# A change to a kernel

A Trainium2 kernel in raw Bass. Each change is traced through the code before it is run; then its result is given, and at the end why.

## The kernel

This version passes the check below. Parts that the changes do not touch are left out, as marked.

~~~python
import math
from collections import namedtuple
from contextlib import ExitStack
import concourse.bass as bass
from concourse import mybir
ALU = mybir.AluOpType
ACT = mybir.ActivationFunctionType
AX = mybir.AxisListType
F32 = mybir.dt.float32
F32R = mybir.dt.float32r
I32 = mybir.dt.int32
BF16 = mybir.dt.bfloat16
P = 128
BANK = 512
HALF = 64
# ... lines 16 to 24 left out
        self.slot, self.nth, self.uses = dict(slot_of), {}, {}
        for unit, slot in slot_of:
# ... lines 27 to 30 left out
        self.eng, self.sem, self.per, self.n = eng, sem, per_step, 0
    def step(self, at):
        self.at, self.n = at, 0
# ... lines 34 to 43 left out
def counter(b, g, steps, ahead=0):
# ... lines 45 to 50 left out
def f32(ap):
    return ap.bitcast(F32)
Engines = namedtuple("Engines", "sync gpsimd tensor scalar vector")
Place = namedtuple("Place", "bank filled nth_filled drained nth_drained free nth_free")
class Map:
    def __init__(self, nc, stage, at):
        self.nc, self.stage, self.at = nc, stage, at
    def __call__(self, name, shape, dt=F32):
        t = self.nc.alloc_sbuf_tensor_at(self.stage + "_" + name, shape, dt, offset=self.at)
        self.at = -(-(self.at + (2 if dt is BF16 else 4) * math.prod(shape[1:])) // 32) * 32
# ... lines 61 to 63 left out
def make_identity(pool, ident, made):
    pool.memset(ident[:, :], 0.0).then_inc(made, 1)
    pool.wait_ge(made, 1)
    pool.affine_select(out=ident[:, :], in_=ident[:, :], compare_op=ALU.not_equal, fill=1.0, base=0,
                       pattern=[[-1, P]], channel_multiplier=1).then_inc(made, 1)
def self_attention(nc, ctx, at, psum, shared, x, norm_w, Wq, Wkv, Wo, q_gamma, k_gamma, acc, x1, ff_weights, ff_sum, ff_mean, ff_scale):
    B, N, DM = x.shape
    H, D = q_gamma.shape
    HG = H // GROUPS
    NP = HG // 2
    GC = HG * D
    KC = DM // P
    R = N // 2
# ... lines 77 to 85 left out
    assert all(w.shape[1] == WN for w in ff_flat) and WN % B == 0
    assert GC == BANK and D == HALF and R <= P and NP == 4
    def steps(order):
        return [(name.rstrip("+"), name.count("+")) for name in order.split()]
    def sem(name):
        return ctx.enter_context(nc.semaphore("sa_" + name))
    bank = {"P0": psum["P0"], "P1": psum["P1"], "P2": psum["T"], "SA": psum["SA"][:, 0:BANK], "SB": psum["SA"][:, BANK:2 * BANK],
            "O0": psum["SB"][:, 0:BANK], "O1": psum["SB"][:, BANK:2 * BANK]}
# ... lines 94 to 99 left out
    ident, zero = shared
# ... lines 101 to 103 left out
    w_hi = [in_held(f"w_hi{i}", [P, KC, GC], F32R) for i in range(3)]
    w_lo = [in_held(f"w_lo{i}", [P, KC, GC], F32R) for i in range(3)]
    stage = in_early("stage", [P, 2, KC, GC])
    ff_in = in_early("ff_in", [P, NW, WC])
    xin = in_early("xin", [R, 2, DM])
    x_sq = in_early("x_sq", [R, 2, DM])
    sq = in_early("sq", [R, 4, DM])
    xt_hi = in_early("xt_hi", [P, KC, N], F32R)
    xt_lo = in_early("xt_lo", [P, KC, N], F32R)
    qs = in_early("qs", [R, 2, GC])
    ks = in_early("ks", [R, 2, GC])
    assert in_early.at <= at["late"]
# ... lines 116 to 119 left out
    q_hi = in_late("q_hi", [P, NP, N], F32R)
    q_lo = in_late("q_lo", [P, NP, N], F32R)
    k_hi = in_late("k_hi", [P, NP, N], F32R)
    k_lo = in_late("k_lo", [P, NP, N], F32R)
    v_hi = in_late("v_hi", [R, 2, NP, VP], F32R)
    v_lo = in_late("v_lo", [R, 2, NP, VP], F32R)
    w_hi.append(in_late("w_hi3", [P, KC, GC], F32R))
    w_lo.append(in_late("w_lo3", [P, KC, GC], F32R))
    o_hi = in_late("o_hi", [P, NP, N], F32R)
    o_lo = in_late("o_lo", [P, NP, N], F32R)
    in_late.at = max(in_late.at, at["rows"])
    y = in_late("y", [R, 2, DM])
    assert in_late.at <= at["rows_end"]
    res = in_late("res", [R, 2, DM])
    sums = in_late("sums", [P, 2, N])
# ... lines 135 to 137 left out
    wnorm = in_late("wnorm", [P, KC])
    gam = in_late("gam", [P, 2, H // 2])
    ss = in_late("ss", [R, 2])
    guard = in_late("guard", [R, 2])
    rq = in_late("rq", [R, 2, HN])
    stats = in_late("stats", [R, 2, 6])
    mv = in_late("mv", [R, 2, 2])
    rs = in_late("rs", [R, 2])
    assert in_late.at <= at["small"]
    UNITS = """XT0 XT1 Q0 K0 Q1 K1 V0 T0 V1 T1 T2 T3""".split()
    units = [(u, f"P{i % 3}") for i, u in enumerate(UNITS)]
    units += [(f"S{h}", ("SA", "SB")[h % 2]) for h in range(HG)]
    units += [(u, f"O{i % 2}") for i, u in enumerate([f"O{p}" for p in range(NP)] + ["Y0", "Y1"])]
    plan = Banks(units)
    slot = plan.slot
    def pair_view(t, c):
        v = t[:, c, :, :]
        return bass.AP(t, v.offset, [v.ap[0], (VP, NP), (2 * D, 2), (1, D)])
    def ps(u):
        return bank[slot[u]]
    filled = {s: sem(f"filled_{s}") for s in bank}
    drained = {s: sem(f"drained_{s}") for s in bank}
    made = sem("made")
    consts = sem("consts")
    gam_ready = sem("gam_ready")
    pads = sem("pads")
    w_in = [sem("w_in0"), sem("w_in1")]
    w_hi_done = sem("w_hi_done")
    w_done = sem("w_done")
    x_in = sem("x_in")
    res_in = sem("res_in")
    ss_done = sem("ss_done")
    rows_done = sem("rows_done")
    xt_hi_done = sem("xt_hi_done")
    sq_done = sem("sq_done")
    reduced = [sem("reduced0"), sem("reduced1")]
    norm_own = [sem("norm_own0"), sem("norm_own1")]
    front_scaled = sem("front_scaled")
    v_hi_done = sem("v_hi_done")
# ... lines 177 to 195 left out
    LAST_USES = ["Q1", "K1", "V1"]
    assert [u for u in UNITS if u in LAST_USES] == LAST_USES
    def weights_after(order):
        return {name: i for i, name in enumerate([name for name, n in order if name in LAST_USES])}
# ... lines 200 to 210 left out
    def drained_count(u, at):
        return at(plan.uses[slot[u]], plan.nth[u] + 2)
    def free_count(u, at):
        return at(plan.uses[slot[u]], plan.nth[u] + 1)
    def step_before(u, at):
        return at(plan.uses[slot[u]], 1)
    def sync(sp):
        sp.dma_start(wnorm[:, :], norm_w.rearrange("(k p) -> p k", p=P), allow_slow_non_contiguous=True).then_inc(consts, 16)
        for t, gamma in enumerate((q_gamma, k_gamma)):
            sp.dma_start(gam[:, t, :], gamma.rearrange("(p t) d -> (t d) p", t=2),
                         allow_slow_non_contiguous=True).then_inc(consts, 16)
        def load_weights(g, which):
            c0 = g * GC
            blocks = [Wq[:, c0:c0 + GC], Wkv[:, c0:c0 + GC], Wkv[:, H * D + c0:H * D + c0 + GC], Wo[c0:c0 + GC, :]]
            for i in which:
# ... lines 226 to 228 left out
                sp.dma_start(stage[:, n % 2], blocks[i].rearrange("(k p) n -> p k n", p=P)).then_inc(w_in[n % 2], 16)
        def load_rows(src, before):
            if before:
                sp.wait_ge(filled[slot["XT1"]], filled_count("XT1", before))
                sp.wait_ge(ss_done, before(2, 2))
            sp.dma_start(xin[:, :, :], src.rearrange("(c r) n -> r c n", r=R)).then_inc(x_in, 16)
        def row(t, b):
            return t[bass.ds(b, 1)].rearrange("o s n -> (o s) n")
        def load_feed_forward(b, before):
            if before:
                sp.wait_ge(ff_added, before(NW, NW))
            for m in range(NW):
                sp.dma_start(ff_in[:, m, :], ff_flat[m][:, bass.ds(b * WC + (WC if before else 0), WC)]).then_inc(ff_loaded[m], 16)
# ... lines 242 to 249 left out
        def store(g, b):
# ... lines 251 to 253 left out
            else:
                sp.wait_ge(drained[slot["Y1"]], drained_count("Y1", at))
# ... lines 256 to 275 left out
    def gpsimd(pool):
        make_identity(pool, ident, made)
        pool.memset(zero[:, :], 0.0).then_inc(made, 1)
        pool.memset(ones[:, :], 1.0).then_inc(made, 1)
        pool.wait_ge(made, 4)
        for t, value in ((v_hi, 1.0), (v_lo, 0.0)):
            pool.memset(t[:, :, :, D:2 * D].bitcast(F32), value).then_inc(pads, 1)
        ORDER = steps("""P1 P2 P3 B0 P4 P5 P6 P7 B1 B2 B3 P0+""")
        def split_weights(h, at):
            pool.wait_ge(p_hi_done, at(HG, h + 1))
            pool.tensor_tensor(p_lo[:, h % NB, :], pr[:, h % NB, :], f32(p_hi[:, h % NB, :]), ALU.subtract).then_inc(p_split, 1)
        def split_output(p, at):
            pool.wait_ge(drained[slot[f"O{p}"]], drained_count(f"O{p}", at))
            if p == 0:
                pool.wait_ge(drained[slot["Y1"]], step_before("Y1", at))
            pool.tensor_tensor(o_hi[:, p, :], o32[:, p % 2, :], zero[:, 0:1].to_broadcast([P, N]), ALU.add).then_inc(o_hi_done, 1)
            pool.wait_ge(o_hi_done, at(NP, p + 1))
            pool.tensor_tensor(o_lo[:, p, :], o32[:, p % 2, :], f32(o_hi[:, p, :]), ALU.subtract).then_inc(o_split, 1)
# ... lines 294 to 298 left out
        def step(b, g):
            batches = batches_of(b, g)
            for name, n in ORDER:
                if batches[n]:
                    do(name, batches[n][1])
        for b in range(-AHEAD, 0):
            step(b, 0)
        for g in range(GROUPS):
            with pool.Fori(0, looped(g)) as b:
                step(b, g)
            for b in range(looped(g), B if g + 1 < GROUPS else B - 1):
                step(b, g)
        return lambda name: do(name, counter(B - 1, GROUPS - 1, B))
# ... lines 312 to 325 stand in the diff
                for t in range(2):
                    if slot[f"XT{t}"] != slot[u]:
                        pe.wait_ge(drained[slot[f"XT{t}"]], drained_count(f"XT{t}", at))
            pe.wait_ge(drained[slot[u]], free_count(u, at))
            passes = [(xs, ws, k) for k in range(KC) for xs, ws in ((xt_hi, w_hi), (xt_hi, w_lo), (xt_lo, w_hi))]
            for n, (xs, ws, k) in enumerate(passes):
# ... lines 332 to 351 stand in the diff
                pe.wait_ge(drained[slot[u]], free_count(u, at))
            pe.wait_ge(drained[slot[f"T{p}"]], drained_count(f"T{p}", at))
            products = ((k_hi, q_hi), (k_hi, q_lo), (k_lo, q_hi))
            for c in range(2):
                for n, (kt, qt) in enumerate(products):
                    for odd, u in enumerate(heads):
                        of = slice(HALF * odd, HALF * odd + HALF)
                        mm = pe.matmul(ps(u)[0:R, c * N:c * N + N], kt[of, p, c * R:c * R + R], qt[of, p, :],
                                       start=(n == 0), stop=(n == len(products) - 1))
                        if c == 1 and n == len(products) - 1:
                            mm.then_inc(filled[slot[u]], 1)
        def values(h, at):
            u = f"O{h // 2}"
            if h % 2 == 0:
                pe.wait_ge(drained[slot[u]], free_count(u, at))
            if h == 0:
                for s in {slot[t]: t for t in ("V0", "V1")}.values():
                    pe.wait_ge(drained[slot[s]], drained_count(s, at))
# ... lines 370 to 372 left out
            for n, (vs, pp, c) in enumerate(passes):
                mm = pe.matmul(ps(u)[:, (h % 2) * N:(h % 2) * N + N], vs[:, c, h // 2, at_v:at_v + P],
                               pp[:, h % NB, c * N:c * N + N], start=(n == 0), stop=(n == len(passes) - 1))
            if h % 2:
                mm.then_inc(filled[slot[u]], 1)
            else:
                mm.then_inc(even_done, 1)
        def project_out(c, at):
            u = f"Y{c}"
            pe.wait_ge(drained[slot[u]], free_count(u, at))
            passes = [(os, ws, p) for p in range(NP) for os, ws in ((o_hi, w_hi), (o_hi, w_lo), (o_lo, w_hi))]
            for n, (os, ws, p) in enumerate(passes):
                if c == 0 and n % 3 == 0:
                    pe.wait_ge(o_split, at(NP, p + 1))
# ... lines 387 to 398 stand in the diff
                project(name, at)
            elif name[0] == "S":
                scores(int(name[1]), at)
            elif name[0] == "O":
                values(int(name[1]), at)
            else:
                project_out(int(name[1]), at)
        def step(b, g):
            batches = batches_of(b, g)
            for name, n in ORDER:
                if batches[n]:
                    if name in WEIGHTS_FOR and isinstance(b, int) and (b + n) % B == 0:
                        pe.wait_ge(w_done, 4 * batches[n][0] + WEIGHTS_FOR[name])
                    elif name == "Y0":
# ... lines 413 to 421 left out
        def add_totals():
            pe.wait_ge(made, 4)
            pe.wait_ge(ff_summed, 1)
            pe.wait_ge(*drained_last("P2"))
            pe.matmul(bank["P2"][:, 0:NW], ones[:, :], ff_sum[:, :], start=True, stop=True).then_inc(ff_total, 1)
        def last(name):
            if name == "total":
                add_totals()
            else:
                if name == "Y0":
# ... lines 432 to 434 left out
    def scalar(act):
        def row_squares(at):
            act.wait_ge(x_in, at(16, 16))
            for c in range(2):
                act.activation(x_sq[:, c, :], xin[:, c, :], ACT.Square, accum_out=ss[:, c:c + 1]).then_inc(ss_done, 1)
        def head_squares(u, at):
            i, c = "QK".index(u[0]), int(u[1])
            act.wait_ge(filled[slot[u]], filled_count(u, at))
            act.activation(sq[:, 2 * c + i, :], ps(u)[0:R, :], ACT.Square).then_inc(sq_done, 1)
        def transposed_qk(g, u, at):
            p = int(u[1])
            act.wait_ge(filled[slot[u]], filled_count(u, at))
            act.activation(q_hi[:, p, :], ps(u)[:, 0:N], ACT.Copy).then_inc(t_hi_done, 1)
            act.activation(k_hi[:, p, :], ps(u)[:, N:2 * N], ACT.Copy, scale=gam[:, 1, g * NP + p:g * NP + p + 1]).then_inc(t_hi_done, 1)
        def clamp(h, at):
            u = f"S{h}"
            act.wait_ge(filled[slot[u]], filled_count(u, at))
            act.activation(th[:, h % NB, :], ps(u)[0:R, 0:2 * N], ACT.Tanh, scale=1.0 / SOFTCLAMP).then_inc(drained[slot[u]], 1)
        def exponentials(h, at):
            act.wait_ge(drained[slot[f"S{h}"]], drained_count(f"S{h}", at))
            act.activation(pr[:, h % NB, :], th[:, h % NB, :], ACT.Exp, scale=SOFTCLAMP * float(D) ** -0.5).then_inc(p_done, 1)
        def weights_hi(h, at):
            act.wait_ge(p_done, at(HG, h + 1))
            act.activation(p_hi[:, h % NB, :], pr[:, h % NB, :], ACT.Copy).then_inc(p_hi_done, 1)
        def weight_sums(p, at):
            u = f"O{p}"
            act.wait_ge(filled[slot[u]], filled_count(u, at))
            if p >= 2:
                act.wait_ge(drained[slot[f"O{p - 2}"]], drained_count(f"O{p - 2}", at))
            act.activation(sums[0:HALF, p % 2, :], ps(u)[HALF:P, 0:N], ACT.Copy).then_inc(sums_done, 1)
            act.activation(sums[HALF:P, p % 2, :], ps(u)[0:HALF, N:2 * N], ACT.Copy).then_inc(sums_done, 1)
        def split_weights(n):
            i = n % 4
            act.wait_ge(w_in[n % 2], 16 * (n // 2 + 1))
            if i == 0:
                act.wait_ge(consts, 16 * 3)
            for k in range(KC):
                scale = 1.0 if i == 3 else wnorm[:, k:k + 1]
                act.activation(w_hi[i][:, k, :], stage[:, n % 2, k, :], ACT.Copy, scale=scale).then_inc(w_hi_done, 1)
        def transposed_x(u, at):
            t = int(u[2])
            act.wait_ge(filled[slot[u]], filled_count(u, at))
            act.activation(xt_hi[:, 2 * t:2 * t + 2, :], ps(u)[:, 0:2 * N].rearrange("p (k n) -> p k n", k=2),
                           ACT.Copy).then_inc(xt_hi_done, 1)
        def values_hi(c, at):
            u = f"V{c}"
            act.wait_ge(filled[slot[u]], filled_count(u, at))
            act.wait_ge(norm_own[0], at(LINKS, LINKS))
            act.activation(pair_view(v_hi, c), ps(u)[0:R, :].rearrange("r (p t d) -> r p t d", t=2, d=D),
                           ACT.Copy, scale=rq[:, 0, 2 * HG + c:2 * HG + c + 1]).then_inc(v_hi_done, 1)
        def add_magnitudes(m, b):
            act.wait_ge(ff_loaded[m], counter(b, 0, B)(16, 16))
            act.activation(ff_in[:, m, :], ff_in[:, m, :], ACT.Abs,
                           accum_out=ff_part[:, m, bass.ds(b, 1)]).then_inc(ff_added, 1)
        def load_residual(g, b, at):
            act.wait_ge(drained[slot["Y1"]], step_before("Y1", at))
            if g:
                act.wait_ge(stored, counter(b, 0, B)(16, 32))
# ... lines 493 to 499 stand in the diff
                row_squares(at)
            elif name[0] == "W":
                if g == 0:
                    add_magnitudes(int(name[1]), b)
            elif name == "L":
                load_residual(g, b, at)
            elif name[0] == "X":
                transposed_x(name, at)
            elif name[0] == "T":
                transposed_qk(g, name, at)
            elif name[0] in "QK":
# ... lines 511 to 513 left out
        def step(b, g):
            batches = batches_of(b, g)
            for name, n in ORDER:
                if batches[n]:
                    if isinstance(b, int) and g * B + b + n == 0:
                        if name == "Q0":
                            split_weights(0)
                            split_weights(1)
                        elif name == "Q1":
                            split_weights(2)
                        elif name == "T0":
                            act.wait_ge(gam_ready, 2)
                    do(name, batches[n][0], b, batches[n][1])
                    if name == "T3" and isinstance(b, int) and g * B + b + n == 0:
# ... lines 528 to 532 left out
        for g in range(GROUPS):
# ... lines 534 to 537 left out
            if g + 1 < GROUPS:
                act.wait_ge(filled[slot["Y1"]], counter(B - 1, g, B)(plan.uses[slot["Y1"]], plan.nth["Y1"] + 1))
                split_weights(4 * (g + 1) + 3)
        return lambda name: do(name, GROUPS - 1, B - 1, counter(B - 1, GROUPS - 1, B))
    def vector(dve):
        ROWS = slice(2 * HG, 2 * HG + 2)
# ... lines 544 to 547 left out
        def head_norms(u, at):
            i, c = "QK".index(u[0]), int(u[1])
            dve.wait_ge(sq_done, at(4, SQUARED.index(u) + 1))
            dve.tensor_reduce(ssq[:, c, i * HG:i * HG + HG], sq[:, 2 * c + i, :].rearrange("r (h d) -> r h d", d=D),
                              AX.X, ALU.add).then_inc(reduced[c], 1)
# ... lines 553 to 564 left out
        def scale_heads(u, at, heads=slice(0, HG)):
            i, c = "QK".index(u[0]), int(u[1])
            dve.wait_ge(norm_own[c], at(LINKS, LINKS))
            rows = ps(u)[0:R, :].rearrange("r (h d) -> r h d", d=D)[:, heads, :]
            factors = rq[:, c, i * HG:i * HG + HG][:, heads]
            return dve.tensor_tensor((qs, ks)[i][:, c, :].rearrange("r (h d) -> r h d", d=D)[:, heads, :], rows,
                                     factors.unsqueeze(2).to_broadcast([R, heads.stop - heads.start, D]), ALU.mult)
        def scale_some(name, at):
            u = name[:2]
            if name[2:] == "a":
                scale_heads(u, at, slice(0, HG // 2)).then_inc(front_scaled, 1)
            elif name[2:] == "b":
                scale_heads(u, at, slice(HG // 2, HG)).then_inc(drained[slot[u]], 1)
            else:
                scale_heads(u, at).then_inc(drained[slot[u]], 1)
        def transposed_qk(g, u, at):
            p = int(u[1])
            dve.wait_ge(t_hi_done, at(2 * NP, 2 * p + 2))
            dve.tensor_tensor(q_lo[:, p, :], ps(u)[:, 0:N], f32(q_hi[:, p, :]), ALU.subtract)
            dve.scalar_tensor_tensor(k_lo[:, p, :], ps(u)[:, N:2 * N], gam[:, 1, g * NP + p:g * NP + p + 1], f32(k_hi[:, p, :]),
                                     ALU.mult, ALU.subtract).then_inc(drained[slot[u]], 1)
        def invert_sums(p, at):
            dve.wait_ge(sums_done, at(2 * NP, 2 * p + 2))
            dve.reciprocal(sums[:, p % 2, :], sums[:, p % 2, :]).then_inc(inverted, 1)
        def normalise(p, at):
            u = f"O{p}"
            dve.wait_ge(inverted, at(NP, p + 1))
            if p >= 2:
                dve.wait_ge(o_split, at(NP, p - 1))
            dve.tensor_tensor(o32[0:HALF, p % 2, :], ps(u)[0:HALF, 0:N], sums[0:HALF, p % 2, :], ALU.mult)
            dve.tensor_tensor(o32[HALF:P, p % 2, :], ps(u)[HALF:P, N:2 * N], sums[HALF:P, p % 2, :],
                              ALU.mult).then_inc(drained[slot[u]], 1)
        def add_residual(c, at):
# ... lines 598 to 601 left out
            dve.wait_ge(filled[slot[u]], filled_count(u, at))
            dve.tensor_tensor(y[:, c, :], ps(u)[0:R, :], res[:, c, :], ALU.add).then_inc(drained[slot[u]], 1)
        def layernorm_link(link, b):
# ... lines 605 to 607 left out
            if link == 0:
                for c in range(2):
                    dve.wait_ge(drained[slot[f"Y{c}"]], drained_count(f"Y{c}", counter(b, 1, B)))
# ... lines 611 to 620 left out
            else:
                for c in range(2):
                    dve.tensor_scalar(y[:, c, :], y[:, c, :], mv[:, c, 0:1], rs[:, c:c + 1], ALU.subtract, ALU.mult).then_inc(y_done, 1)
        for used in drained.values():
            dve.sem_inc(used, 1)
        dve.sem_inc(stored, 16)
        dve.wait_ge(consts, 16 * 3)
        dve.tensor_scalar(gam[:, :, :], gam[:, :, :], 1.0, float(D) ** 0.5, ALU.add, ALU.mult).then_inc(gam_ready, 1)
        dve.wait_ge(gam_ready, 1)
        dve.tensor_tensor(gam[:, 1, :], gam[:, 0, :], gam[:, 1, :], ALU.mult).then_inc(gam_ready, 1)
        dve.wait_ge(gam_ready, 2)
        def weights_lo(n):
            i = n % 4
            for k in range(KC):
                dve.wait_ge(w_hi_done, KC * n + k + 1)
                scale = 1.0 if i == 3 else wnorm[:, k:k + 1]
                lo = dve.scalar_tensor_tensor(w_lo[i][:, k, :], stage[:, n % 2, k, :], scale, f32(w_hi[i][:, k, :]), ALU.mult, ALU.subtract)
            lo.then_inc(w_done, 1)
        def transposed_x(u, at):
            t = int(u[2])
            dve.wait_ge(xt_hi_done, at(2, t + 1))
            dve.tensor_tensor(xt_lo[:, 2 * t:2 * t + 2, :], ps(u)[:, 0:2 * N].rearrange("p (k n) -> p k n", k=2),
                              f32(xt_hi[:, 2 * t:2 * t + 2, :]), ALU.subtract).then_inc(drained[slot[u]], 1)
        def values_lo(c, at):
            u = f"V{c}"
            dve.wait_ge(v_hi_done, at(2, c + 1))
            rows = ps(u)[0:R, :].rearrange("r (p t d) -> r p t d", t=2, d=D)
            for t in range(2):
                at_v = slice(2 * D * t, 2 * D * t + D)
                lo = dve.scalar_tensor_tensor(v_lo[:, c, :, at_v], rows[:, :, t, :], rq[:, 0, 2 * HG + c:2 * HG + c + 1],
                                              f32(v_hi[:, c, :, at_v]), ALU.mult, ALU.subtract)
# ... lines 652 to 658 stand in the diff
            if name == "G":
                mean_squares(at)
            elif name[0] == "F":
                if g:
                    layernorm_link(int(name[1:]), b)
            elif name[0] == "X":
                transposed_x(name, at)
            elif name[0] == "T":
                transposed_qk(g, name, at)
            elif name[0] == "H":
                head_norms(name[1:], at)
# ... lines 670 to 675 left out
        def step(b, g):
            batches = batches_of(b, g)
            for name, n in ORDER:
                if batches[n] and not (isinstance(b, int) and g * B + b + n == GROUPS * B - 1 and name[0] in "ID") and not (
                        isinstance(b, int) and g * B + b == GROUPS * B - 2 and name[0] == "F"):
                    if isinstance(b, int) and g * B + b + n == 0:
                        if name == "HQ0":
# ... lines 683 to 687 left out
                    if name == "T3" and isinstance(b, int) and g * B + b + n == 0:
                        weights_lo(3)
                    if name == "Y1" and last_of_group(b, g, n):
# ... lines 691 to 695 left out
        for g in range(GROUPS):
# ... lines 697 to 700 left out
            if g == 0:
                dve.wait_ge(ff_added, NW * B)
                dve.tensor_reduce(ff_sum[:, :], ff_part[:, :, :], AX.X, ALU.add).then_inc(ff_summed, 1)
        def mean_magnitudes():
            dve.wait_ge(ff_total, 1)
            dve.tensor_scalar(ff_mean[:, :], bank["P2"][:, 0:NW], 1.0 / (P * WN), 1e-5, ALU.mult, ALU.max).then_inc(ff_meaned, 1)
# ... lines 707 to 717 left out
    def filled_last(u):
        return filled[slot[u]], filled_count(u, at_end)
    def drained_last(s):
        return drained[s], at_end(plan.uses[s], plan.uses[s] + 1)
    def free_for(u):
        return {"CT00": [drained_last("P0"), drained_last("P1")], "S0.0": [drained_last(s) for s in ("SA", "SB", "O0", "O1")],
                "T0.0": [drained_last("P2"), (ff_meaned, 1)], "O0": [(y_done, 2 * B)]}.get(u, [])
    return Engines(sync, gpsimd, tensor, scalar, vector), free_for, filled_last("V1"), (w_done, 4 * GROUPS), (ff_scaled, 1)
def cross_attention(nc, ctx_mem, mem, psum, shared, sa_free, sa_projected, sa_stage_free, ff_scaled, x1, ctx, Wq, Wk, Wv, Wo, bo, acc, x2, ff_held, ff_weights, ff_ternary, ff_scale):
    B, N, DM = x1.shape
    _, S, CD = ctx.shape
    H = Wq.shape[1] // HALF
    D = HALF
    HG = H // GROUPS
    NP = HG // 2
    GC = HG * D
    KC, CC = DM // P, CD // P
    R = N // 2
    J = 126
# ... lines 737 to 739 left out
    JN = [J] * (JC - 2) + [JL, J]
    JH = JC // 2
    SH = S // 2 + 1
    S1 = S - SH
    SK = S // 2
    VH = HG // 2
    VC = VH * D
    assert GC == BANK and R <= P and SH <= BANK and JC == 6 and SH % 2 == 0 and S % 2 == 0 and HG == 8 and KC == 4 and CC == 3
# ... lines 748 to 754 left out
    PB = 3
    def steps(order):
        return [(name.rstrip("+"), name.endswith("+")) for name in order.split()]
    def sem(name):
        return ctx_mem.enter_context(nc.semaphore("ca_" + name))
    ident, zero = shared
# ... lines 761 to 770 left out
    xin = in_held("xin", [R, 2, DM])
    assert in_held.at == mem["held"] + sum(2 * t.shape[1] for t in ff_held) and WC <= 2 * GC
    xt = in_early("xt", [P, 2, KC, N], F32R)
    xt_hi, xt_lo = xt[:, 0], xt[:, 1]
# ... lines 775 to 793 left out
    in_late.at = mem["rows"]
# ... lines 795 to 801 left out
    in_late.at = max(in_late.at, mem["small"])
# ... lines 803 to 810 left out
    UNITS = """XT0 XT1 CT00 Q0 CT01 CT02 CT10 CT11 V00 V01 V02 Q1 Q2 CT12 K00 K01 K10 K11 K20 K21 V03 Q3 V04 V05 V10 K30 K31
# ... lines 812 to 836 left out
    def ps(u, at):
        return psum[slot_of(u, at)]
    filled = {s: sem("filled_" + s) for s in psum}
    drained = {s: sem("drained_" + s) for s in psum}
# ... lines 841 to 854 left out
    xt_hi_done = sem("xt_hi_done")
# ... lines 856 to 885 left out
    def in_loop(u, at):
        s = slot_of(u, at)
        return Place(psum[s], filled[s], filled_count(u, at), drained[s], drained_count(u, at), drained[s], free_count(u, at))
    def at_end(u, at):
        for s, units in END_UNITS.items():
            if u in units:
# ... lines 892 to 894 left out
                elif s == plans[-1].slot[u]:
                    free = drained[s], free_count(u, at)
# ... lines 897 to 907 left out
    def drained_count(u, at):
        s = slot_of(u, at)
        return at(plan_of(at).uses[s], plan_of(at).nth[u] + 2) + more_before(s, at)
    def free_count(u, at):
        s = slot_of(u, at)
        return at(plan_of(at).uses[s], plan_of(at).nth[u] + 1) + more_before(s, at)
# ... lines 914 to 928 left out
        first, step = (D, D) if lo else (0, 3 * D)
# ... lines 930 to 958 left out
    def sync(sp):
        def load_weights(g, first, last):
            c0 = g * GC
            blocks = [Wq[:, c0:c0 + GC], Wk[:, c0:c0 + GC], Wv[:, c0:c0 + GC], Wo[c0:c0 + GC, :]]
            for at, (i, k) in enumerate(CHUNKS[g][first:last], first):
                n = g * W + at
                if g and at in EARLY:
                    sp.dma_start(waiting(n), blocks[i][k * P:k * P + P, :]).then_inc(spare_in, 16)
# ... lines 967 to 969 left out
                sp.dma_start(stage[:, n % 2, :], blocks[i][k * P:k * P + P, :]).then_inc(w_in[n % 2], 16)
        def load_x(src, before):
            if before:
                sp.wait_ge(xt_hi_done, before(2, 2))
            sp.dma_start(xin[:, :, :], src.rearrange("(c r) n -> r c n", r=R)).then_inc(x_in, 16)
# ... lines 975 to 981 left out
        def keep_x(n, at):
            sp.wait_ge(drained[slot_of("XT1", at)], drained_count("XT1", at))
            sp.dma_start(xt_kept[n], f32(xt[:, :, :, :])).then_inc(xt_stored, 16)
        def keep_context(n, at):
            for a, keys in enumerate(HALVES):
                u = f"CT{a}2"
                sp.wait_ge(drained[slot_of(u, at)], drained_count(u, at))
# ... lines 989 to 1016 left out
        def rest(ff_first, ff_second, ff_third):
            first = at_front
            sp.sem_inc(stored, 16)
# ... lines 1020 to 1025 left out
            for g in range(GROUPS):
                for b in range(B):
# ... lines 1028 to 1037 left out
                    elif b == B - 1:
                        sp.wait_ge(ff_out, 16 * NW * WB * GROUPS)
                        for bank in ("P0", "P1"):
                            sp.wait_ge(drained[bank], uses_in_all(bank) + 1)
# ... lines 1042 to 1063 left out
                    if b == WB and g + 1 < GROUPS:
                        sp.wait_ge(xt_hi_done, 2 * B)
# ... lines 1066 to 1076 left out
    def gpsimd(pool):
# ... lines 1078 to 1081 left out
        def split_output(p, at, place):
# ... lines 1083 to 1085 left out
            pool.wait_ge(o_summed, at(NP, p + 1))
            pool.tensor_tensor(o_hi[:, p, :], o32[:, p % 2, :], zero[:, 0:1].to_broadcast([P, N]), ALU.add).then_inc(o_hi_done, 1)
            pool.wait_ge(o_hi_done, at(NP, p + 1))
            pool.tensor_tensor(o_lo[:, p, :], o32[:, p % 2, :], f32(o_hi[:, p, :]), ALU.subtract).then_inc(o_split, 1)
        ORDER = steps("""B0 N4.1 N5.1 FR0 B1 FC0 N6.0 N7.0 FT0 N6.1 N7.1 FR1 B2 FC1 N0.0+ N1.0+ FT1 N0.1+ N1.1+ FR2 B3 FC2 KX N2.0+ N3.0+ FT2 N2.1+ N3.1+ N4.0+ N5.0+ KC""")
        def round_weights(m, at):
            pool.wait_ge(ff_in, at(16 * NW, 16 * (m + 1)))
            pool.sem_inc(ff_turns, 1)
            pool.tensor_scalar(ff_chunk, ff_chunk, ff_scale[:, m:m + 1], ROUND, ALU.mult, ALU.add).then_inc(ff_rounded, 1)
        def clip_weights(m, at):
            pool.wait_ge(ff_rounded, at(NW, m + 1))
            pool.sem_inc(ff_turns, 1)
            pool.tensor_scalar(ff_chunk, ff_chunk, ROUND - 1.0, ROUND + 1.0, ALU.max, ALU.min).then_inc(ff_clipped, 1)
        def ternary_weights(m, at):
            pool.wait_ge(ff_clipped, at(NW, m + 1))
            pool.sem_inc(ff_turns, 1)
            pool.tensor_scalar(ff_small, ff_chunk, -ROUND, None, ALU.add).then_inc(ff_done, 1)
        def load_kept_x(n, before):
            pool.wait_ge(xt_stored, 16 * B)
            pool.wait_ge(filled[slot_of("Q3", before)], filled_count("Q3", before))
            pool.dma_start(xt[:, :, :, :], xt_kept[n].rearrange("o p t k n -> (o p) t k n")).then_inc(kept_x_in, 16)
        def load_kept_context(n, before):
            for a in range(2):
                pool.wait_ge(ct_stored[a], 16 * B)
            for u in ("K31", "V15"):
                pool.wait_ge(filled[slot_of(u, before)], filled_count(u, before))
            for keys, loaded in zip((slice(0, JH * J), slice(JH * J, S)), kept_ctx_in):
                pool.dma_start(ct[:, :, :, keys], ct_kept[n, :, :, :, keys].rearrange("o p t k n -> (o p) t k n")).then_inc(loaded, 16)
        def do(name, at, place=in_loop):
# ... lines 1115 to 1118 left out
        def step(at, ahead, chunk=None, kept=None):
# ... lines 1120 to 1145 left out
    def tensor(pe):
# ... lines 1147 to 1151 left out
        def transpose_x(u, at):
            t = int(u[2])
            pe.wait_ge(x_in, at(16, 16))
            for k in (2 * t, 2 * t + 1):
                for c in range(2):
                    col = (k % 2) * N + c * R
                    mm = pe.transpose(ps(u, at)[:, col:col + R], xin[:, c, k * P:k * P + P], ident[0:R, 0:R])
            return mm
        def kept_in(source, at):
            pe.wait_ge(kept_x_in if source == "x" else kept_ctx_in[source], at(16, 16) - 16 * B)
        def transpose_context(u, at):
# ... lines 1163 to 1167 left out
            for j in range(JH):
                n = JL if JH * a + j == JC - 1 else J
                mm = pe.transpose(ps(u, at)[:, j * J:j * J + n], ctx_in[0:n, JH * a + j, k * P:k * P + P], ident[0:n, 0:n])
            return mm
        def project_q(u, at):
# ... lines 1173 to 1178 left out
            for n, (k, ws, xs) in enumerate(todo):
                mm = pe.matmul(ps(u, at)[:, 0:N], ws[:, k, p * P:p * P + P], xs[:, k, :], start=(n == 0), stop=(n == len(todo) - 1))
            return mm
        def project_k(u, at):
# ... lines 1183 to 1188 left out
            for n, (k, ws, cs) in enumerate(todo):
                mm = pe.matmul(ps(u, at)[:, 0:SH], ws[:, k, p * P:p * P + P], cs[:, k, a * S1:a * S1 + SH],
                               start=(n == 0), stop=(n == len(todo) - 1))
            return mm
        def project_v(u, at):
# ... lines 1194 to 1199 left out
            for n, (k, cs, ws) in enumerate(todo):
                mm = pe.matmul(ps(u, at)[0:J, 0:VC], cs[:, k, J0[j]:J0[j] + J], ws[:, k, vh * VC:vh * VC + VC],
# ... lines 1202 to 1207 left out
        def scores(p, c, at):
# ... lines 1209 to 1215 left out
            for half in range(2):
                for n, (qs, ks) in enumerate(products):
                    for odd, u in enumerate(heads):
                        of = slice(HALF * odd, HALF * odd + HALF)
                        mm = pe.matmul(ps(u, at)[0:R, BANK * half:BANK * half + SH], qs[of, p, c * R:c * R + R],
# ... lines 1221 to 1223 left out
        def transpose_weights(h, t, at, place):
            to = place(f"T{h}.{t}", at)
# ... lines 1226 to 1228 left out
            for n, (j, c) in enumerate(BLOCKS[t]):
                mm = pe.transpose(to.bank[0:J, n * R:n * R + R], pr[:, h % PB, c, J0[j]:J0[j] + J], ident[0:R, 0:R])
            mm.then_inc(to.filled, 1)
        def values(h, at, place):
            to, source = place(f"O{h}", at), [place(f"T{h}.{t}", at) for t in range(3)]
# ... lines 1234 to 1240 left out
            for j in range(JC):
                mm = pe.matmul(to.bank[:, 0:2 * N], v_st[0:JN[j], j, h, :], big[0:JN[j], h % 2, j, :, :].rearrange("s l n -> s (l n)"),
                               start=(j == 0), stop=(j == JC - 1))
            mm.then_inc(to.filled, 1)
        def project_out(c, at, place):
            to = place(f"Y{c}", at)
            pe.wait_ge(to.free, to.nth_free)
            todo = passes(NP, o_hi, o_lo, w_hi[3], w_lo[3])
            for n, (p, os, ws) in enumerate(todo):
                if c == 0 and n % 3 == 0:
                    pe.wait_ge(o_split, at(NP, p + 1))
                mm = pe.matmul(to.bank[0:R, 0:DM], os[:, p, c * R:c * R + R], ws[:, p, :], start=(n == 0), stop=(n == len(todo) - 1))
            mm.then_inc(to.filled, 1)
        ORDER = steps("""XT0+ XT1+ S2.1 T3.0 CT00+ Q0+ T3.1 CT01+ O2 T3.2 CT02+ CT10+ S3.0 T4.0 CT11+ O3 T4.1 V00+ V01+ T4.2 S3.1 V02+
# ... lines 1255 to 1257 left out
        def do(name, at, place=in_loop):
# ... lines 1259 to 1268 left out
        def step(g, at, ahead, weights=0):
# ... lines 1270 to 1298 left out
    def scalar(act):
# ... lines 1300 to 1347 left out
        def lower_values(h, at, place):
            source = place(f"O{h}", at)
            act.wait_ge(source.filled, source.nth_filled)
            to, p = HALF * (h % 2), h // 2
# ... lines 1352 to 1354 left out
        ORDER = steps("""XT0+ XT1+ T3.0 CT00+ S4.1 Q0+ T3.1 CT01+ S5.1 O2 T3.2 CT02+ CT10+ T4.0 CT11+ S6.0 O3 T4.1 S7.0 V00+ V01+ T4.2
# ... lines 1356 to 1358 left out
        def do(name, at, place=in_loop):
# ... lines 1360 to 1397 left out
    def vector(dve):
# ... lines 1399 to 1493 left out
        ORDER = steps("""XT0+ XT1+ M4.1 T3.0 CT00+ M5.1 Q0+ T3.1 CT01+ R4.1 R5.1 O2 T3.2 CT02+ CT10+ M6.0 T4.0 CT11+ M7.0 O3 T4.1 R6.0
# ... lines 1495 to 1498 left out
        def do(name, at, g=None, b=None, place=in_loop):
# ... lines 1500 to 1580 left out
def feed_forward(nc, ctx, at, psum, ident, ca_free, held, x2, F, wt, wmean, out):
    M, DM = x2.shape
    KC, FC, FB = DM // P, F // P, F // BANK
    T = M // P
    OC = DM // P
    assert M % P == 0 and DM == BANK and FB == 4 and KC == 4
    def sem(name):
        return ctx.enter_context(nc.semaphore("ff_" + name))
# ... lines 1589 to 1594 left out
    xin = in_early("xin", [P, DM])
# ... lines 1596 to 1622 left out
    made = sem("made")
# ... lines 1624 to 1702 left out
    def tensor(pe):
        pe.sem_inc(y_filled, 1)
        def transpose_x(t):
            pe.wait_ge(xq_done, t + 2)
            pe.wait_ge(xqt_done, t)
            for k in range(KC):
                mm = pe.transpose(xt_ps[:, k * P:k * P + P], xq[:, k * P:k * P + P], ident_b[:, :])
            mm.then_inc(xt_filled, 1)
        def gate_up(t, first, blocks):
            if blocks[0] == 0:
                pe.wait_ge(xqt_done, t + 1)
            for f in blocks:
                for m, (done, used) in enumerate(((gate_filled, sg_done), (up_filled, h_done))):
                    if not first or f >= 2:
                        pe.wait_ge(used, FB * t + f - 1)
                    for k in range(KC):
                        mm = pe.matmul(gu_ps[(2 * f + m) % 4][:, :], xqt[:, k, :], wt[m][:, k * F + f * BANK:k * F + f * BANK + BANK],
                                       start=(k == 0), stop=(k == KC - 1))
                    mm.then_inc(done, 1)
        def transpose_h(t, first, blocks):
            for q in blocks:
# ... lines 1724 to 1727 left out
                for j in range(4 * q, 4 * q + 4):
                    mm = pe.transpose(ht_ps[q % 2][:, (j % 4) * P:(j % 4) * P + P], hq[:, j * P:j * P + P], ident_b[:, :])
                mm.then_inc(ht_filled, 1)
        def down(t, ahead=None):
            pe.wait_ge(y_summed, t + 1)
            for k in range(FC):
# ... lines 1734 to 1737 left out
                mm = pe.matmul(y_ps[:, :], hqt[:, k, :], wt[2][:, k * DM:k * DM + DM], start=(k == 0), stop=(k == FC - 1))
# ... lines 1739 to 1750 left out
        def tile(t, first=False, ahead=True):
# ... lines 1752 to 1815 left out
    def vector(dve):
        for used in (xq_done, y_summed):
            dve.sem_inc(used, 1)
        X = 5
        LN = 4
        H = 2 + 2
# ... lines 1822 to 1836 left out
        def hidden(t, f, first=False):
# ... lines 1838 to 1956 left out
def layers(nc, base, held, x, ctx_768, norm_w, Wq, Wkv, Wo, q_gamma, k_gamma, xWq, xWk, xWv, xWo, bo, acc1, x1, acc2, x2, weights,
           ternary, total, mean, scale, out):
    EARLY = 66208
    with ExitStack() as ctx:
# ... lines 1961 to 1967 left out
        psum = {s: ctx.enter_context(nc.psum_tensor(f"att_ps_{s}", [P, 2 * BANK], F32)) for s in ("SA", "SB")}
        psum.update({s: ctx.enter_context(nc.psum_tensor(f"att_ps_{s}", [P, BANK], F32)) for s in ("T", "O", "P0", "P1")})
# ... lines 1970 to 2033 left out
def decoder_layer(nc, x, ctx_768, norm_w, Wq, Wkv, Wo, q_gamma, k_gamma, xWq, xWk, xWv, xWo, bo, w_gate, w_up, w_down, out):
    def rows(name):
# ... lines 2036 to 2070 left out
~~~

## The check

Each version is built for the chip and then run in the instruction-level simulator with its race detector on. The run must end, and the outputs must be finite and agree with the reference within bounds. A version can fail by a data race, a semaphore race, a deadlock, NaN or inf, wrong values, a read of memory that it has not written, or a refusal by the build. The simulator fills memory that was never written with NaN and refuses most reads of bytes that still belong to an earlier tile.

## Change 1, to the kernel above

~~~diff
--- before.py
+++ after.py
@@ -312,14 +312,30 @@
     def tensor(pe):
         pe.wait_ge(made, 2)
         pe.wait_ge(pads, 2)
-        def transpose_x(u, at):
+        TOP, REST = slice(0, HALF), slice(HALF, R)
+        def transpose_rows(to, rows):
+            bank, tile, first = to
+            return pe.transpose(bank[:, first + rows.start:first + rows.stop], tile[rows], ident[rows, rows])
+        def transpose_two(units, blocks):
+            assert slot[units[0]] != slot[units[1]]
+            pe.wait_ge(made, 2)
+            for a, b in zip(*blocks):
+                transpose_rows(a, TOP)
+                transpose_rows(b, REST)
+            for a, b in zip(*blocks):
+                second = transpose_rows(b, TOP)
+                first = transpose_rows(a, REST)
+            second.then_inc(filled[slot[units[1]]], 1)
+            first.then_inc(filled[slot[units[0]]], 1)
+        def x_blocks(u):
+            t = int(u[2])
+            return [(ps(u), xin[:, c, k * P:k * P + P], (k % 2) * N + c * R) for k in (2 * t, 2 * t + 1) for c in range(2)]
+        def transpose_x(at):
             pe.wait_ge(x_in, at(16, 16))
-            pe.wait_ge(drained[slot[u]], free_count(u, at))
-            for kk in range(2):
-                for c in range(2):
-                    k = 2 * int(u[2]) + kk
-                    mm = pe.transpose(ps(u)[:, kk * N + c * R:kk * N + c * R + R], xin[:, c, k * P:k * P + P], ident[0:R, 0:R])
-            mm.then_inc(filled[slot[u]], 1)
+            units = ("XT0", "XT1")
+            for u in units:
+                pe.wait_ge(drained[slot[u]], free_count(u, at))
+            transpose_two(units, [x_blocks(u) for u in units])
         def project(u, at):
             i, c = "QKV".index(u[0]), int(u[1])
             if u == PROJECTED[0]:
@@ -332,20 +348,29 @@
                 mm = pe.matmul(ps(u)[0:R, :], xs[:, k, c * R:c * R + R], ws[i][:, k, :],
                                start=(n == 0), stop=(n == len(passes) - 1))
             mm.then_inc(filled[slot[u]], 1)
+        def front_ready(at):
+            for s in ("Q0", "K0"):
+                pe.wait_ge(drained[slot[s]], drained_count(s, at))
+            pe.wait_ge(front_scaled, at(2, 2))
+        def back_ready(at):
+            for s in ("Q1", "K1"):
+                pe.wait_ge(drained[slot[s]], drained_count(s, at))
+        def qk_blocks(u):
+            p = int(u[1])
+            return [(ps(u), t[:, c, p * P:p * P + P], i * N + c * R) for i, t in enumerate((qs, ks)) for c in range(2)]
         def transpose_qk(u, at):
-            p = int(u[1])
             pe.wait_ge(drained[slot[u]], free_count(u, at))
-            if p == 0:
-                for s in ("Q0", "K0"):
-                    pe.wait_ge(drained[slot[s]], drained_count(s, at))
-                pe.wait_ge(front_scaled, at(2, 2))
-            elif p == NP // 2:
-                for s in ("Q1", "K1"):
-                    pe.wait_ge(drained[slot[s]], drained_count(s, at))
-            for i, t in enumerate((qs, ks)):
-                for c in range(2):
-                    mm = pe.transpose(ps(u)[:, i * N + c * R:i * N + c * R + R], t[:, c, p * P:p * P + P], ident[0:R, 0:R])
+            if u == "T0":
+                front_ready(at)
+            for bank, tile, first in qk_blocks(u):
+                mm = pe.transpose(bank[:, first:first + R], tile, ident[0:R, 0:R])
             mm.then_inc(filled[slot[u]], 1)
+        def transpose_middle(at):
+            units = ("T1", "T2")
+            for u in units:
+                pe.wait_ge(drained[slot[u]], free_count(u, at))
+            back_ready(at)
+            transpose_two(units, [qk_blocks(u) for u in units])
         def scores(p, at):
             heads = [f"S{2 * p + odd}" for odd in range(2)]
             for u in heads:
@@ -387,12 +412,14 @@
                 mm = pe.matmul(ps(u)[0:R, :], os[:, p, c * R:c * R + R], ws[3][:, p, :],
                                start=(n == 0), stop=(n == len(passes) - 1))
             mm.then_inc(filled[slot[u]], 1)
-        ORDER = steps("""S1 O0 O1 S2 Q0+ O2 O3 K0+ S3 O4 O5 Q1+ O6 O7 K1+ V0+ Y0 T0+ V1+ S0+ T1+ T2+ Y1 XT0++ T3+ XT1++""")
+        ORDER = steps("""S1 O0 O1 S2 Q0+ O2 O3 K0+ S3 O4 O5 Q1+ O6 O7 K1+ V0+ Y0 T0+ V1+ S0+ T12+ Y1 T3+ X++""")
         PROJECTED = [u for u in UNITS if u[0] != "X"]
         WEIGHTS_FOR = {next(u for u in PROJECTED if u[0] == kind): i + 1 for i, kind in enumerate("QKV")}
         def do(name, at):
-            if name[0] == "X":
-                transpose_x(name, at)
+            if name == "X":
+                transpose_x(at)
+            elif name == "T12":
+                transpose_middle(at)
             elif name[0] == "T":
                 transpose_qk(name, at)
             elif name[0] in "QKV":
@@ -493,7 +520,7 @@
             src = acc if g else x
             act.dma_start(res[:, :, :], src[b].rearrange("(c r) n -> r c n", r=R)).then_inc(res_in, 16)
         ORDER = steps("""A2 A3 E2 E3 P2 B0 A4 P3 W0 Q0+ E4 A5 P4 E5 W1 B1 P5 K0+ A6 A7 E6 E7 P6 B2 P7 W2 Q1+ B3 L K1+ V0+ T0+ X++ V1+
-                   A0+ A1+ T1+ T2+ E0+ P0+ E1+ P1+ XT0++ T3+ XT1++""")
+                   A0+ A1+ T1+ T2+ E0+ P0+ E1+ P1+ T3+ XT0++ XT1++""")
         WEIGHTS_AFTER = weights_after(ORDER)
         def do(name, g, b, at):
             if name == "X":
@@ -652,7 +679,7 @@
             lo.then_inc(drained[slot[u]], 1)
         ORDER = steps("""HK0+ D1 N0.0+ N0.1+ N0.2+ N0.3+ N0.4+ N0.5+ N0.6+ N0.7+ N0.8+ N0.9+ N0.10+ I2 N0.11+ Q0+ K0+ D2 I3 HQ1+ D3
                    HK1+ N1.0+ N1.1+ N1.2+ N1.3+ N1.4+ N1.5+ N1.6+ N1.7+ N1.8+ N1.9+ N1.10+ N1.11+ Q1a+ K1a+ Q1b+ K1b+ T0+ V0+ Y0
-                   V1+ T1+ T2+ G++ Y1 F0 XT0++ XT1++ T3+ F1 F2 F3 F4 F5 F6 F7 F8 F9 F10 I0+ D0+ F11 F12 HQ0++ F13 F14 I1+""")
+                   V1+ T1+ T2+ G++ Y1 F0 T3+ XT0++ XT1++ F1 F2 F3 F4 F5 F6 F7 F8 F9 F10 I0+ D0+ F11 F12 HQ0++ F13 F14 I1+""")
         WEIGHTS_AFTER = {"T0": 0, "V0": 1, "V1": 2}
         SQUARED = ["Q0", "K0", "Q1", "K1"]
         def do(name, g, b, at):
~~~

### Trace

1. Hunks in diff order.
 - PE helpers: `transpose_rows` and `transpose_two` split each transpose into rows `TOP` (0..63) and `REST` (64..R-1). `transpose_x` now handles XT0 and XT1 together. Touches `xin`, `ident`, the two banks of XT0/XT1 and their `filled` semaphores.
 - `transpose_qk`: waits moved into `front_ready` and `back_ready`. New `transpose_middle` does T1 and T2 together, reading `qs`, `ks`.
 - PE `ORDER` and `do`: `T1+ T2+ Y1 XT0++ T3+ XT1++` becomes `T12+ Y1 T3+ X++`.
 - ACT `ORDER`: T3 moves ahead of XT0.
 - DVE `ORDER`: T3 moves ahead of XT0 and XT1.

2. Bank map. `units` gives `P{i % 3}`: XT0 P0, XT1 P1, Q0 P2, K0 P0, Q1 P1, K1 P2, V0 P0, T0 P1, V1 P2, T1 P0, T2 P1, T3 P2. The assert `slot[units[0]] != slot[units[1]]` holds for (P0, P1) in both pairs. "P2" is `psum["T"]`; P0 and P1 are separate one-bank tensors.

3. Are the operands legal? For XT0, `x_blocks` gives columns 0, R, N, N+R with N = 2R. `TOP` fills 64 columns from `first`, and `REST` fills `first+64` to `first+R`; together they cover the old `first:first+R`. The moving operand is `ident[64:R, 64:R]`, starting at partition 64 like `tile[64:R]`. The diagonal block is an identity. The Trainium skill permits row tiles at 0/32/64/96 when both operands start there. R is not printed; `R <= P` is, and the split supposes R above 64. The contraction has only the rows of its own block, and outputs are disjoint columns, so no sums are needed. Operands close.

4. Can the new order deadlock? PE `T12` needs P0 free after V0 (DVE `V0+`), P1 free after T0 (DVE `T0+`), and the Q1 and K1 drains (DVE `Q1b+ K1b+`). All precede DVE `T1+`, and their ACT producers `V0+ T0+` precede ACT `T1+`. DVE `Y0` sits between, but PE issues Y0 before T0. PE `T3` needs P2 free after V1, which DVE does before `T1+`. PE `X++` needs P0 free after T1 and P1 free after T2; both drains precede DVE `T3+`. ACT and DVE now take T3 before XT0, matching PE. DVE `Y1` waits for PE Y1, which precedes T3. No cycle in the printed lines.

5. Counts. Each unit still makes one `filled` increment: `second.then_inc(filled[slot[units[1]]], 1)` and `first.then_inc(filled[slot[units[0]]], 1)`. On P0 the sequence XT0, K0, V0, T1 is unchanged; on P1 XT1, Q1, T0, T2; on P2 Q0, K1, V1, T3. So `filled_count` values stay valid. The increment for XT1 sits on its last TOP, after all its RESTs in program order, and matmuls complete in program order by the Trainium skill (TensorE page). A consumer of either bank therefore sees its unit complete.

6. Issue order inside `transpose_two`, four blocks each, a = XT0 on P0, b = XT1 on P1. First loop: a0T b0R a1T b1R a2T b2R a3T b3R. Second loop: b0T a0R b1T a1R b2T a2R b3T a3R. `second` ends as b3T, `first` as a3R. So `filled[P1]` (XT1) is raised by b3T, and one more instruction, a3R, follows it and still reads `xin[64:R, 1, P:2P]` (block k=1, c=1).

7. Who overwrites `xin`? `load_rows` on the sync queue: `sp.wait_ge(filled[slot["XT1"]], filled_count("XT1", before))`, then `sp.wait_ge(ss_done, before(2, 2))`, then `sp.dma_start(xin[:, :, :], ...)`. Before the change XT1's last transpose was the last reader of `xin` on PE, so XT1's count covered XT0 as well. Now that count is reached at b3T while a3R may not have read. Does `ss_done` cover it? It is raised by ACT `row_squares`, which waits only on `x_in`; it says nothing about PE. No wait on `filled[slot["XT0"]]` stands in `load_rows`. The DMA writes all R rows of both chunks, including a3R's bytes. The write after read is unordered.

8. Does anything else on sync order it? The callers are partly left out (lines 256 to 275). The printed `store` waits on `drained` of Y1, for a Y1 that PE issues before X in that step; that cannot cover a3R. In-order completion on PE orders a3R after b3T, which is the wrong direction to help. The count is met at b3T, so the load can be issued with a3R outstanding; it recurs at each batch that reloads `xin`.

9. Same question for T12: T2's `filled` on P1 is raised before T1's last REST read of `qs`/`ks`. Writers are DVE `scale_heads` of the next batch. DVE passes `T1+`, which needs `t_hi_done` from ACT, which waits `filled` of T1, raised by that last REST. Ordered.

10. Row tiles in one bank. The seam of the two loops issues b3R (row tile 64, bank P1) immediately followed by b0T (row tile 0, bank P1). The Trainium skill (PSUM page) says different row tiles may not access the same bank at the same time and that software must synchronise them. Within each loop neighbours use different banks, as `scores` does with SA and SB. At the seam only queue order stands: `pe.wait_ge(made, 2)` is at the head, not between the loops, and it is already met. Different row groups can overlap, so b3R and b0T can both be writing P1. The columns are disjoint but the bank × quadrants are the same: a PSUM bank conflict. It occurs in T12 as well (T2's REST then T2's TOP, in P1).

11. xt_hi reuse after moving XT0: ACT writes `xt_hi` after `V1+`, whose wait on `filled` V1 follows the projections. DVE's `xt_lo` write likewise comes after its V1. This closes.

12. Weighing. Counts, operands and waits for deadlock hold. Two faults remain, both unordered accesses: the `xin` reload guarded by XT1 alone while XT0's last REST still reads, and the seam where two row tiles write bank P1. Neither depends on values, and the seam stands in the very first X step. Both point to a data race reported by the detector.

Verdict before the run: it fails with a data race (chance of passing: 9 in 100).

### Result

The version failed with a data race.

~~~text
PsumBankConflict: PSUM bank conflict (core 0): PE WRITE(att_ps_P1) and the earlier PE WRITE(att_ps_P1) both use PSUM bank 7, partitions 0-31, and nothing orders them: the earlier instruction is PE instruction #8 and engine PE is only synchronized with PE instructions through #0. PSUM collision: two Tensor Engine matmuls from different row tiles (stationary operands at SBUF partitions 64 and 0, tiling mode 64x128) write the same PSUM bank quadrant (partitions 0-127 and 0-127) without ordering. The PE array runs different row tiles of one tiling mode concurrently; on trn2 this is NRT error 1004 (PSUM_COLLISION) at 4 or more fp32 columns per matmul and silently wrong sums at 1-2 columns.
Prior Instruction I-1691 :  PE Matmult out=[dt.float32@att_ps_P1_set+400:[[512, 128], [1, 48]]] in=[dt.float32@att_ident_52_set+8256:[[128, 48], [1, 48]], dt.float32@sa_xin_62_set+66432:[[1024, 48], [1, 128]]] start_tensor_calc=True stop_tensor_calc=True is_transpose=True tile_size=(64, 128) tile_position=(64, 0) 
Current Instruction I-1692 :  PE Matmult out=[dt.float32@att_ps_P1_set:[[512, 128], [1, 64]]] in=[dt.float32@att_ident_52_set:[[128, 64], [1, 64]], dt.float32@sa_xin_62_set+256:[[1024, 64], [1, 128]]] start_tensor_calc=True stop_tensor_calc=True is_transpose=True tile_size=(64, 128) tile_position=(0, 0) 
~~~

## Trying a fix

Step 10 found this fault: I-1691 is b3R (48 rows, tile position 64) and I-1692 is b0T (64 rows, position 0), both in att_ps_P1. A counted completion wait must part the loops. Step 7's xin reload is mended too, by ending on XT1.

~~~diff
--- before.py
+++ after.py
@@ -174,4 +174,5 @@
     norm_own = [sem("norm_own0"), sem("norm_own1")]
     front_scaled = sem("front_scaled")
+    halves_done = sem("halves_done")
     v_hi_done = sem("v_hi_done")
     t_hi_done = sem("t_hi_done")
@@ -317,13 +318,15 @@
             bank, tile, first = to
             return pe.transpose(bank[:, first + rows.start:first + rows.stop], tile[rows], ident[rows, rows])
-        def transpose_two(units, blocks):
+        def transpose_two(units, blocks, halves):
             assert slot[units[0]] != slot[units[1]]
             pe.wait_ge(made, 2)
             for a, b in zip(*blocks):
                 transpose_rows(a, TOP)
-                transpose_rows(b, REST)
+                half = transpose_rows(b, REST)
+            half.then_inc(halves_done, 1)
+            pe.wait_ge(halves_done, halves)
             for a, b in zip(*blocks):
+                first = transpose_rows(a, REST)
                 second = transpose_rows(b, TOP)
-                first = transpose_rows(a, REST)
             second.then_inc(filled[slot[units[1]]], 1)
             first.then_inc(filled[slot[units[0]]], 1)
@@ -336,5 +339,5 @@
             for u in units:
                 pe.wait_ge(drained[slot[u]], free_count(u, at))
-            transpose_two(units, [x_blocks(u) for u in units])
+            transpose_two(units, [x_blocks(u) for u in units], at(2, 1))
         def project(u, at):
             i, c = "QKV".index(u[0]), int(u[1])
@@ -371,5 +374,5 @@
                 pe.wait_ge(drained[slot[u]], free_count(u, at))
             back_ready(at)
-            transpose_two(units, [qk_blocks(u) for u in units])
+            transpose_two(units, [qk_blocks(u) for u in units], at(2, 2))
         def scores(p, at):
             heads = [f"S{2 * p + odd}" for odd in range(2)]
~~~

The wait on b3R completes the first loop before either bank changes row tile, in X and T12. XT1's count now comes last, so it covers every xin read. Per batch X precedes T12, which precedes the next X, so counts 1 and 2 of two alternate. Risks are one more semaphore and a fault in left-out lines that the conflict hid; both look small. Chance of passing: 86 in 100.

The patched version passed the check.

The run confirms that the wait on `halves_done` cures the conflict in the check; the patched version was not run on a chip. The swap of `first` and `second` was not tested alone. "XT1's count now comes last, so it covers every xin read" holds for PE only: ACT's `row_squares` also reads `xin`, and `ss_done` covers that. Overlap across the two loops is given up; the pairing within each loop stays. That counts 1 and 2 of two alternate rests in part on `counter` and `batches_of`, whose lines are left out.

## Why change 1 failed

The deciding rule is in the message and on the PSUM page that step 10 cites: software must order writes of different row tiles of one tiling mode into one bank and quadrant, and disjoint columns do not help. Before the change every X, T1 and T2 transpose took `ident[0:R, 0:R]`, so no bank received two row tiles within one fill, and the drained waits separated the fills. A chip can meet the fault too: the PSUM page measured error 1004 at four or more fp32 columns, and these writes have 48 and 64.

The trace in hindsight. The first forecast, of a data race, was right, and step 10 decided it. Step 10 names only P1's seam; P0 has the same hazard, since a3T (row tile 0) and a0R (row tile 64) also had no wait between them, and the patched version's one wait covers both banks. Step 3's supposition that R exceeds 64 is settled by the 48-column REST: R = 112. Step 8 notes that the callers of `load_rows` are partly left out, so an order on the sync queue in those lines is not excluded. No run reported the `xin` reload of step 7; in the patched version XT1's last transpose is issued last, so its `filled` count follows the PE reads of `xin`. The T12 seam was not reached in the failing run; the patched version has the same wait there, with `at(2, 2)`.

To carry over. When a matmul or a transpose is split by rows into row tiles, list for each PSUM bank which row tiles write it during one fill, loop seams included: disjoint columns and PE queue order do not separate two row tiles of one tiling mode in one bank and quadrant, while a wait on the earlier write's completion does.
